# A change to a kernel

A Trainium2 kernel in raw Bass. Each change is traced through the code before it is run; then its result is given, and at the end why.

## The inputs

From the reference program:

~~~python
kernel_name = 'mk_vit_tower_d1_tok_img1024_r4_8afc2c'
~~~

The reference program's inputs, by name, type and shape:

~~~text
x: float32 [64, 3, 96, 96]
L0_tok_ln1_w: float32 [768]
L0_tok_ln1_b: float32 [768]
L0_tok_lin_w: float32 [768, 256]
L0_tok_lin_b: float32 [256]
L0_tok_ln2_w: float32 [256]
L0_tok_ln2_b: float32 [256]
L0_tok_pos_embedding: float32 [1, 37, 256]
L0_tok_cls_token: float32 [1, 1, 256]
L0_attn_Wq: float32 [256, 256]
L0_attn_bq: float32 [256]
L0_attn_Wk: float32 [256, 256]
L0_attn_bk: float32 [256]
L0_attn_Wv: float32 [256, 256]
L0_attn_bv: float32 [256]
L0_attn_Wo: float32 [256, 256]
L0_attn_bo: float32 [256]
L0_ffn_Wg: float32 [256, 1024]
L0_ffn_bg: float32 [1024]
L0_ffn_Wu: float32 [256, 1024]
L0_ffn_bu: float32 [1024]
L0_ffn_Wd: float32 [1024, 256]
L0_ffn_bd: float32 [256]
L0_ffn_Wq: float32 [256, 512]
L0_ffn_keys: float32 [4, 64, 2, 64]
L0_ffn_down_embed: float32 [1024, 256]
L0_ffn_up_embed: float32 [1024, 256]
~~~

## The kernel

This version passes the check below. Parts that the changes do not touch are left out, as marked.

~~~python
from contextlib import ExitStack
import concourse.bass as bass
from concourse import mybir
F32 = mybir.dt.float32
BF16 = mybir.dt.bfloat16
ALU = mybir.AluOpType
ACT = mybir.ActivationFunctionType
AX = mybir.AxisListType.X
B, CH, IMG, P = 64, 3, 96, 16
NP_ = (IMG // P) ** 2
S = NP_ + 1
PD = P * P * CH
D = 256
H, DK = 16, 16
G = 3
R = G * S
C = R + 1
NA = -(-B // G)
KP = PD // 128
KD = D // 128
HC = H // KD
HB = H // 4
N = B * S
NB = -(-N // 128)
F = 1024
KF = F // 128
PH, NK, RET = 4, 64, 64
NE = 1024
XR = NE // NK
T8 = 8
EPS = 1e-5
BIG = 65536.0
def late(t, n):
    return not isinstance(t, int) or t >= n
def steps(engine, body, n, ahead, behind):
    first = -ahead
    lo = 4
    hi = n - ahead
    hi -= (hi - lo) % 2
    for t in range(first, lo):
        body(t // 2, t % 2, lambda k, t=t: 0 <= t + k < n)
    with engine.Fori(lo // 2, hi // 2) as j:
        for u in (0, 1):
            body(j, u, lambda k: True)
    for t in range(hi, n + behind):
        body(t // 2, t % 2, lambda k, t=t: 0 <= t + k < n)
def tile_at(j, u, k):
    q = u + k
    return 2 * j + q, j + q // 2, q % 2
def vit_tower(nc, I, out, h1_dram):
    with ExitStack() as ctx:
        def sb(name, shape, dt=F32):
            return ctx.enter_context(nc.sbuf_tensor(name, shape, dt))
        def sem(name):
            return ctx.enter_context(nc.semaphore(name))
        ident = sb("ident", [128, 128])
        nident = sb("nident", [C, C])
        headmask = sb("headmask", [128, HC])
        lin_w = sb("lin_w", [128, KP, D])
        ln1_w = sb("ln1_w", [128, KP])
        ln1_b = sb("ln1_b", [128, KP])
        ln1_b_rep = sb("ln1_b_rep", [128, KP, C])
        lin_bias = sb("lin_bias", [C, D])
        ln2_w = sb("ln2_w", [C, D])
        pos = sb("pos", [C, D])
        pos_add = sb("pos_add", [C, D])
        wq = sb("wq", [128, KD, D])
        wk = sb("wk", [128, KD, D])
        wv = sb("wv", [128, KD, D])
        wo = sb("wo", [128, KD, D])
        bq = sb("bq", [128, KD])
# ... lines 72 to 98 left out
        rep_ready = sem("rep_ready")
        fold_ready = sem("fold_ready")
        bias_ps = sem("bias_ps")
        pos_ready = sem("pos_ready")
# ... lines 103 to 105 left out
        with ExitStack() as ca:
            def sa(name, shape, dt=F32):
                return ca.enter_context(nc.sbuf_tensor(name, shape, dt))
            def pa(name, shape):
                return ca.enter_context(nc.psum_tensor(name, shape, F32))
# ... lines 111 to 119 left out
            rstd = sa("rstd", [C, 3, 2])
            xT = sa("xT", [128, KP, C])
            y = sa("y", [C, D])
            yn = sa("yn", [C, D])
# ... lines 124 to 126 left out
            hn = sa("hn", [C, D])
            hnT = sa("hnT", [128, KD, C])
            qT = sa("qT", [128, KD, C])
            kT = sa("kT", [128, KD, C])
            qTb = sa("qTb", [128, KD, C], BF16)
            q_exp = sa("q_exp", [128, KD, HC, C])
            k_exp = sa("k_exp", [128, KD, HC, C], BF16)
            v_aug = sa("v_aug", [C, 2, H, DK + 1])
            mx = sa("mx", [C, H])
            diag = sa("diag", [C + 4, H, C], BF16)
            pT = sa("pT", [C, H, C])
            rden = sa("rden", [C, H])
            o = sa("o", [C, D])
# ... lines 140 to 142 left out
            ps_y = pa("ps_y", [128, 512])
            ps_l = pa("ps_l", [128, 512])
            ps_o = pa("ps_o", [128, 512])
            ps_s = pa("ps_s", [128, 4, 512])
            x_loaded = [ctx.enter_context(nc.semaphore(f"x_loaded{u}")) for u in (0, 1)]
# ... lines 148 to 153 left out
            ve_ready = [ctx.enter_context(nc.semaphore(f"ve_ready{k}")) for k in range(3)]
# ... lines 155 to 158 left out
            xT_ps = sem("xT_ps")
            xT_ready = sem("xT_ready")
            lin_ps = sem("lin_ps")
            y_ready = sem("y_ready")
            yn_ready = sem("yn_ready")
# ... lines 164 to 169 left out
            qk_ps = sem("qk_ps")
            v_ps = sem("v_ps")
            qk_ready = sem("qk_ready")
            qb_ready = sem("qb_ready")
            kexp_ready = sem("kexp_ready")
            qexp_ready = sem("qexp_ready")
            v_ready = sem("v_ready")
            s_ps = sem("s_ps")
            max_ready = sem("max_ready")
            diag_ready = sem("diag_ready")
            st_ps = sem("st_ps")
            p_ready = sem("p_ready")
            pv_ps = sem("pv_ps")
            rden_ready = sem("rden_ready")
            o_ready = sem("o_ready")
            oT_ps = sem("oT_ps")
            oT_ready = sem("oT_ready")
            wo_ps = sem("wo_ps")
            h1_ready = sem("h1_ready")
            block = ca.enter_context(nc.Block())
            loads_a = [
                (ident[:, :], I["ident"]), (headmask[:, :], I["headmask"]),
                (nident[:, :], I["nident"]), (mask_f[:, :], I["mask"]),
                (ln1_w[:, :], I["ln1_w"]), (ln1_b[:, :], I["ln1_b"]),
                (lin_w[:, :, :], I["lin_w"]),
                (lin_bias[:, :], I["lin_b"].to_broadcast([C, D])),
                (wq[:, :, :], I["wq"]), (wk[:, :, :], I["wk"]), (wv[:, :, :], I["wv"]),
                (wo[:, :, :], I["wo"]), (bq[:, :], I["bq"]), (bk[:, :], I["bk"]),
                (bv[:, :], I["bv"].to_broadcast([C, D])), (bo[:, :], I["bo"].to_broadcast([C, D])),
# ... lines 199 to 215 left out
            def _(sp):
                def load_x(t, j, u):
                    if late(t, 2):
                        sp.wait_ge(xn_ready, t - 1)
                    sp.dma_start(xin[:, u, :], I["x"][t, :, :]).then_inc(x_loaded[u], 16)
                def store(t, j, u):
                    sp.wait_ge(h1_ready, t + 1)
                    if isinstance(t, int) and t == NA - 1:
                        new = B - (NA - 1) * G
                        sp.dma_start(h1_dram[(B - new) * S:B * S, :],
                                     h1[R - new * S:R, u, :]).then_inc(h1_stored[u], 16)
                    else:
                        sp.dma_start(h1_dram[bass.ds(t * R, R), :], h1[0:R, u, :]).then_inc(h1_stored[u], 16)
                def body(j, u, has):
                    if has(4):
                        load_x(*tile_at(j, u, 4))
                    if has(-1):
                        store(*tile_at(j, u, -1))
# ... lines 234 to 249 left out
            def _(pool):
# ... lines 251 to 258 left out
                def make_rstd(k, t, var, dst):
                    pool.tensor_tensor(ve[:, k, :], var, eps[0:C, :], ALU.add).then_inc(ve_ready[k], 1)
                    pool.wait_ge(ve_ready[k], t + 1)
                    return pool.tensor_tensor(dst, ve[:, k, :], mhalf[0:C, :], ALU.pow)
                def body(j, u, has):
                    if has(1):
                        t, _, u1 = tile_at(j, u, 1)
                        pool.wait_ge(mv2_ready, t + 1)
                        make_rstd(1, t, mv2[:, u1, 1:2], rstd[:, 1, u1:u1 + 1]).then_inc(rstd2_ready, 1)
                    if has(3):
                        t, _, u3 = tile_at(j, u, 3)
                        pool.wait_ge(mv1_ready, t + 1)
                        make_rstd(0, t, mv1[:, u3, 1:2], rstd[:, 0, u3:u3 + 1]).then_inc(rstd1_ready, 1)
                    if has(1):
                        t, _, u1 = tile_at(j, u, 1)
                        pool.wait_ge(mv3_ready, t + 1)
                        make_rstd(2, t, mv3[:, u1, 1:2], rstd[:, 2, u1:u1 + 1]).then_inc(rstd3_ready, 1)
                    if has(0):
                        t = tile_at(j, u, 0)[0]
                        pool.wait_ge(max_ready, t + 1)
                        pool.tensor_tensor(diag[0:C, :, :],
                                           nident[:, :].unsqueeze(1).to_broadcast([C, H, C]),
                                           mx[:, :].unsqueeze(2).to_broadcast([C, H, C]),
                                           ALU.mult).then_inc(diag_ready, 1)
                    if has(1):
                        t, _, u1 = tile_at(j, u, 1)
                        pool.wait_ge(h_ready, t + 1)
                        if late(t, 2):
                            pool.wait_ge(h1_ready, t - 1)
                        pool.tensor_tensor(hb[:, u1, :], h[:, u1, :], bo[:, :], ALU.add).then_inc(hb_ready, 1)
                steps(pool, body, NA, 3, 1)
            @block.vector
            def _(dve):
                dve.wait_ge(w_a, n_loads_a)
                dve.tensor_copy(mask_b[:, :], mask_f[:, :]).then_inc(mask_ready, 1)
                dve.tensor_copy(ln1_b_rep[:, :, :],
                                ln1_b[:, :].unsqueeze(2).to_broadcast([128, KP, C])).then_inc(rep_ready, 1)
                dve.memset(v_aug[:, :, :, :], 1.0).then_inc(rep_ready, 1)
                dve.wait_ge(bias_ps, 1)
                dve.tensor_tensor(lin_bias[:, :], ps_l[0:C, 0:D], lin_bias[:, :], ALU.add).then_inc(rep_ready, 1)
                dve.tensor_tensor(lin_w[:, :, :], lin_w[:, :, :],
                                  ln1_w[:, :].unsqueeze(2).to_broadcast([128, KP, D]),
                                  ALU.mult).then_inc(fold_ready, 1)
                dve.wait_ge(w_b, n_loads_rows)
                dve.tensor_tensor(pos_add[:, :], pos_add[:, :], pos[:, :], ALU.add).then_inc(pos_ready, 1)
                dve.wait_ge(pos_ready, 1)
                dve.wait_ge(rep_ready, 3)
                def normalise(t, j, u):
                    dve.wait_ge(pv_ps, t + 1)
                    pv = ps_o[0:C, 0:H * (DK + 1)].rearrange("p (h d) -> p h d", h=H)
                    dve.reciprocal(rden[:, :], pv[:, :, DK]).then_inc(rden_ready, 1)
                    dve.wait_ge(rden_ready, t + 1)
                    dve.tensor_tensor(o[:, :].rearrange("p (h d) -> p h d", h=H), pv[:, :, 0:DK],
                                      rden[:, :].unsqueeze(2).to_broadcast([C, H, DK]),
                                      ALU.mult).then_inc(o_ready, 1)
                def row_max(t, j, u):
                    dve.wait_ge(s_ps, t + 1)
                    dve.tensor_reduce(mx[:, :], ps_s[0:C, :, 0:HB * C].rearrange("p b (h k) -> p b h k", h=HB),
                                      AX, ALU.max).then_inc(max_ready, 1)
                def residual(t, j, u):
                    dve.wait_ge(wo_ps, t + 1)
                    dve.wait_ge(hb_ready, t + 1)
                    if late(t, 2):
                        dve.wait_ge(h1_stored[u], 16 * j)
                    dve.tensor_tensor(h1[:, u, :], ps_o[0:C, 0:D], hb[:, u, :], ALU.add).then_inc(h1_ready, 1)
                def stats1(t, j, u):
                    dve.wait_ge(x_loaded[u], 16 * (j + 1))
                    dve.bn_stats(st1[:, u, 0:6], xin[:, u, 0:PD // 2])
                    if late(t, 3):
                        dve.wait_ge(st2_ready, t - 1)
                    dve.bn_stats(st1[:, u, 6:12], xin[:, u, PD // 2:PD]).then_inc(st1_ready, 1)
                def aggregate(ready, mv, st, done, t, u):
                    if isinstance(t, int):
                        dve.wait_ge(ready, t + 1)
                    dve.bn_aggr(mv[:, u, :], st[:, u, :]).then_inc(done, 1)
                def norm1(t, j, u):
                    dve.wait_ge(rstd1_ready, t + 1)
                    if late(t, 2):
                        dve.wait_ge(xT_ps, t - 1)
                        dve.wait_ge(st3_ready, t - 1)
                    dve.tensor_scalar(xn[:, u, :], xin[:, u, :], mv1[:, u, 0:1], rstd[:, 0, u:u + 1],
                                      ALU.subtract, ALU.mult).then_inc(xn_ready, 1)
                def embed(t, j, u):
                    dve.wait_ge(lin_ps, t + 1)
                    dve.tensor_tensor(y[:, :], ps_l[0:C, 0:D], lin_bias[:, :], ALU.add).then_inc(y_ready, 1)
                    dve.wait_ge(y_ready, t + 1)
                    dve.bn_stats(st2[:, u, :], y[:, :]).then_inc(st2_ready, 1)
                def layer_norm2(t, j, u):
                    if not isinstance(t, int):
                        dve.wait_ge(st1_ready, t + 3)
                    dve.wait_ge(rstd2_ready, t + 1)
                    dve.tensor_scalar(yn[:, :], y[:, :], mv2[:, u, 0:1], rstd[:, 1, u:u + 1],
                                      ALU.subtract, ALU.mult).then_inc(yn_ready, 1)
                def tokens(t, j, u):
                    dve.wait_ge(yn_ready, t + 1)
                    dve.tensor_tensor(yw[:, :], yn[:, :], ln2_w[:, :], ALU.mult).then_inc(yw_ready, 1)
                    dve.wait_ge(yw_ready, t + 1)
                    dve.tensor_tensor(h[:, u, :], yw[:, :], pos_add[:, :], ALU.add).then_inc(h_ready, 1)
                    dve.wait_ge(h_ready, t + 1)
                    dve.bn_stats(st3[:, u, :], h[:, u, :]).then_inc(st3_ready, 1)
                def norm3(t, j, u):
                    dve.wait_ge(rstd3_ready, t + 1)
                    dve.tensor_scalar(hn[:, :], h[:, u, :], mv3[:, u, 0:1], rstd[:, 2, u:u + 1],
                                      ALU.subtract, ALU.mult).then_inc(hn_ready, 1)
                def expand(t, j, u):
                    mask = headmask[:, :].unsqueeze(2).to_broadcast([128, HC, C])
                    dve.wait_ge(v_ps, t + 1)
                    dve.tensor_tensor(v_aug[:, u, :, 0:DK], ps_l[0:C, 0:D].rearrange("p (h d) -> p h d", h=H),
                                      bv[:, :].rearrange("p (h d) -> p h d", h=H), ALU.add).then_inc(v_ready, 1)
                    dve.wait_ge(qk_ready, t + 1)
                    for c in range(KD):
                        i = dve.tensor_tensor(k_exp[:, c, :, :], kT[:, c, :].unsqueeze(1).to_broadcast([128, HC, C]),
                                              mask, ALU.mult)
                    i.then_inc(kexp_ready, 1)
                    for c in range(KD):
                        i = dve.tensor_tensor(q_exp[:, c, :, :], qT[:, c, :].unsqueeze(1).to_broadcast([128, HC, C]),
                                              mask, ALU.mult)
                    i.then_inc(qexp_ready, 1)
                def body(j, u, has):
                    t1, u1 = tile_at(j, u, 1)[::2]
                    t3, u3 = tile_at(j, u, 3)[::2]
                    if has(1):
                        embed(*tile_at(j, u, 1))
                    if has(3):
                        stats1(*tile_at(j, u, 3))
                    if has(1):
                        aggregate(st2_ready, mv2, st2, mv2_ready, t1, u1)
                    if has(-1):
                        normalise(*tile_at(j, u, -1))
                    if has(1):
                        layer_norm2(*tile_at(j, u, 1))
                    if has(3):
                        aggregate(st1_ready, mv1, st1, mv1_ready, t3, u3)
                    if has(1):
                        tokens(*tile_at(j, u, 1))
                    if has(3):
                        norm1(*tile_at(j, u, 3))
                    if has(1):
                        aggregate(st3_ready, mv3, st3, mv3_ready, t1, u1)
                    if has(0):
                        row_max(*tile_at(j, u, 0))
                    if has(1):
                        norm3(*tile_at(j, u, 1))
                    if has(-1):
                        residual(*tile_at(j, u, -1))
                    if has(1):
                        expand(*tile_at(j, u, 1))
                steps(dve, body, NA, 3, 1)
            @block.scalar
            def _(act):
                def copy_xT(t, j, u):
                    act.wait_ge(xT_ps, t + 1)
                    if late(t, 1):
                        act.wait_ge(lin_ps, t)
                    act.activation(xT[:, 0:4, :], ps_x[:, 0:4 * C].rearrange("p (k c) -> p k c", k=4), ACT.Copy)
                    act.activation(xT[:, 4:KP, :], ps_y[:, 0:2 * C].rearrange("p (k c) -> p k c", k=2),
                                   ACT.Copy).then_inc(xT_ready, 1)
                def copy_oT(t, j, u):
                    act.wait_ge(oT_ps, t + 1)
                    act.activation(oT[:, :, :], ps_o[:, 0:KD * C].rearrange("p (k c) -> p k c", k=KD),
                                   ACT.Copy).then_inc(oT_ready, 1)
                def copy_hnT(t, j, u):
                    act.wait_ge(hnT_ps, t + 1)
                    act.activation(hnT[:, :, :], ps_y[:, 0:KD * C].rearrange("p (k c) -> p k c", k=KD),
                                   ACT.Copy).then_inc(hnT_ready, 1)
                def exp_scores(t, j, u):
                    act.wait_ge(st_ps, t + 1)
                    for b in range(4):
                        i = act.activation(pT[:, b * HB:(b + 1) * HB, :],
                                           ps_s[0:C, b, 0:HB * C].rearrange("p (h q) -> p h q", h=HB),
                                           ACT.Exp, scale=float(DK) ** -0.5)
                    i.then_inc(p_ready, 1)
                def copy_qk(t, j, u):
                    act.wait_ge(qk_ps, t + 1)
                    if late(t, 1):
                        act.wait_ge(qexp_ready, t)
                    for c in range(KD):
                        act.activation(kT[:, c, :], ps_x[:, (KD + c) * C:(KD + c + 1) * C], ACT.Identity,
                                       bias=bk[:, c:c + 1])
                    for c in range(KD):
                        i = act.activation(qT[:, c, :], ps_x[:, c * C:(c + 1) * C], ACT.Identity,
                                           bias=bq[:, c:c + 1])
                    i.then_inc(qk_ready, 1)
                    act.wait_ge(qk_ready, t + 1)
                    act.activation(qTb[:, :, :], qT[:, :, :], ACT.Copy).then_inc(qb_ready, 1)
                def body(j, u, has):
                    if has(-1):
                        copy_oT(*tile_at(j, u, -1))
                    if has(1):
                        copy_hnT(*tile_at(j, u, 1))
                    if has(0):
                        exp_scores(*tile_at(j, u, 0))
                    if has(1):
                        copy_qk(*tile_at(j, u, 1))
                    if has(2):
                        copy_xT(*tile_at(j, u, 2))
                for dst, src in loads_b:
                    act.dma_start(dst, src).then_inc(w_b2, 16)
                act.wait_ge(w_a, n_loads_a)
                steps(act, body, NA, 3, 1)
                act.wait_ge(w_b2, 16 * len(loads_b))
            @block.tensor
            def _(pe):
                pe.wait_ge(w_a, n_loads_a)
                pe.wait_ge(rep_ready, 1)
                for k in range(KP):
                    i = pe.matmul(ps_l[0:C, 0:D], ln1_b_rep[:, k, :], lin_w[:, k, :], start=k == 0, stop=k == KP - 1)
                i.then_inc(bias_ps, 1)
                pe.wait_ge(mask_moved, 16 * (H // HB + 1))
                def transpose_x(t, j, u):
                    pe.wait_ge(xn_ready, t + 1)
                    if late(t, 1):
                        pe.wait_ge(qk_ready, t)
                    for k in range(KP):
                        dst = ps_x[:, k * C:(k + 1) * C] if k < 4 else ps_y[:, (k - 4) * C:(k - 3) * C]
                        i = pe.transpose(dst, xn[:, u, k * 128:(k + 1) * 128], ident[0:C, 0:C])
                    i.then_inc(xT_ps, 1)
                def transpose_o(t, j, u):
                    pe.wait_ge(o_ready, t + 1)
                    for k in range(KD):
                        i = pe.transpose(ps_o[:, k * C:(k + 1) * C], o[:, k * 128:(k + 1) * 128], ident[0:C, 0:C])
                    i.then_inc(oT_ps, 1)
                def scores_for_max(t, j, u):
                    pe.wait_ge(kexp_ready, t + 1)
                    pe.wait_ge(qb_ready, t + 1)
                    if late(t, 1):
                        pe.wait_ge(p_ready, t)
                    for b in range(4):
                        c, s0 = b // 2, (b % 2) * HB
                        pe.matmul(ps_s[0:C, b, 0:HB * C], qTb[:, c, :], k_exp[:, c, s0:s0 + HB, :],
                                  start=True, stop=False)
                        i = pe.matmul(ps_s[0:C, b, 0:HB * C], mask_b[:, 0:C], mask_b[:, 2 * C:2 * C + HB * C],
                                      start=False, stop=True)
                    i.then_inc(s_ps, 1)
                def project_o(t, j, u):
                    pe.wait_ge(oT_ready, t + 1)
                    for k in range(KD):
                        i = pe.matmul(ps_o[0:C, 0:D], oT[:, k, :], wo[:, k, :], start=k == 0, stop=k == KD - 1)
                    i.then_inc(wo_ps, 1)
                def linear(t, j, u):
                    pe.wait_ge(xT_ready, t + 1)
                    if late(t, 1):
                        pe.wait_ge(v_ready, t)
                    else:
                        pe.wait_ge(fold_ready, 1)
                    for k in range(KP):
                        i = pe.matmul(ps_l[0:C, 0:D], xT[:, k, :], lin_w[:, k, :], start=k == 0, stop=k == KP - 1)
                    i.then_inc(lin_ps, 1)
                def scores(t, j, u):
                    pe.wait_ge(qexp_ready, t + 1)
                    pe.wait_ge(max_ready, t + 1)
                    for b in range(4):
                        c, s0 = b // 2, (b % 2) * HB
                        pe.matmul(ps_s[0:C, b, 0:HB * C], kT[:, c, :], q_exp[:, c, s0:s0 + HB, :],
                                  start=True, stop=False)
                def transpose_hn(t, j, u):
                    pe.wait_ge(hn_ready, t + 1)
                    for k in range(KD):
                        i = pe.transpose(ps_y[:, k * C:(k + 1) * C], hn[:, k * 128:(k + 1) * 128], ident[0:C, 0:C])
                    i.then_inc(hnT_ps, 1)
                def shift(t, j, u):
                    pe.wait_ge(diag_ready, t + 1)
                    for b in range(4):
                        i = pe.matmul(ps_s[0:C, b, 0:HB * C], sum_lhs[:, :], diag[:, b * HB:(b + 1) * HB, :],
                                      start=False, stop=True)
                    i.then_inc(st_ps, 1)
                def project_qkv(t, j, u):
                    pe.wait_ge(hnT_ready, t + 1)
                    for w, at in ((wq, 0), (wk, KD)):
                        for m in range(KD):
                            for k in range(KD):
                                i = pe.matmul(ps_x[:, (at + m) * C:(at + m + 1) * C],
                                              w[:, k, m * 128:(m + 1) * 128], hnT[:, k, :],
                                              start=k == 0, stop=k == KD - 1)
                    i.then_inc(qk_ps, 1)
                    for k in range(KD):
                        i = pe.matmul(ps_l[0:C, 0:D], hnT[:, k, :], wv[:, k, :], start=k == 0, stop=k == KD - 1)
                    i.then_inc(v_ps, 1)
                def weighted_values(t, j, u):
                    pe.wait_ge(p_ready, t + 1)
                    pe.wait_ge(v_ready, t + 1)
                    if late(t, 1):
                        pe.wait_ge(h1_ready, t)
                    for n in range(H):
                        i = pe.matmul(ps_o[0:C, n * (DK + 1):(n + 1) * (DK + 1)], pT[:, n, :],
                                      v_aug[:, u, n, :], start=True, stop=True)
                    i.then_inc(pv_ps, 1)
                def body(j, u, has):
                    if has(0):
                        scores_for_max(*tile_at(j, u, 0))
                    if has(-1):
                        transpose_o(*tile_at(j, u, -1))
                        project_o(*tile_at(j, u, -1))
                    if has(0):
                        scores(*tile_at(j, u, 0))
                    if has(1):
                        transpose_hn(*tile_at(j, u, 1))
                    if has(0):
                        shift(*tile_at(j, u, 0))
                    if has(1):
                        project_qkv(*tile_at(j, u, 1))
                    if has(2):
                        transpose_x(*tile_at(j, u, 2))
                        linear(*tile_at(j, u, 2))
                    if has(0):
                        weighted_values(*tile_at(j, u, 0))
                steps(pe, body, NA, 3, 1)
        with ExitStack() as cb:
            def sbb(name, shape, dt=F32):
                return cb.enter_context(nc.sbuf_tensor(name, shape, dt))
            def pb(name, shape):
                return cb.enter_context(nc.psum_tensor(name, shape, F32))
            hx = sbb("hx", [128, 4, D])
            hxb = sbb("hxb", [128, 2, D])
            stf = sbb("stf", [128, 2, 6])
            mvf = sbb("mvf", [128, 2, 2])
            vef = sbb("vef", [128, 1])
            rstdf = sbb("rstdf", [128, 2])
            hf = sbb("hf", [128, D])
            hfT = sbb("hfT", [128, KD, 128])
            sims = sbb("sims", [128, 2, 2, PH, NK])
            gate = sbb("gate", [128, 2, KF, 128])
            gate_t = sbb("gate_t", [128, 2, KF, 128])
            upp = sbb("upp", [128, 2, KF, 128])
            act_a = sbb("act_a", [128, KF, 128])
            hid = sbb("hid", [128, KF, 128])
            de_t = sbb("de_t", [128, NE])
            silu2 = sbb("silu2", [128, NE])
            top = sbb("top", [128, 2, PH, T8])
            grid = sbb("grid", [128, PH, T8, T8])
            best = sbb("best", [128, PH, T8])
            rel = sbb("rel", [128, PH, T8])
            erel = sbb("erel", [128, PH, T8])
            neg_m = sbb("neg_m", [128, PH])
            zsum = sbb("zsum", [128, PH])
            rz = sbb("rz", [128, PH])
            pair = sbb("pair", [128, PH, XR, NK])
            epair = sbb("epair", [128, PH, XR, NK])
            picked = sbb("picked", [128, PH])
            rest = sbb("rest", [128, PH])
            restw = sbb("restw", [128, PH])
            rest1 = sbb("rest1", [128, 1])
            coef = sbb("coef", [128, 2, NE])
            wgt = sbb("wgt", [128, NE])
            wT = sbb("wT", [128, NE // 128, 128])
            res = sbb("res", [128, 2, D])
            ps_m = pb("ps_m", [128, 512])
            ps_out = pb("ps_out", [128, 512])
            ps_e = pb("ps_e", [128, 2, 512])
            ps_g = pb("ps_g", [128, 2, 512])
            ps_u = pb("ps_u", [128, 2, 512])
            names = ("w_loaded w2_ready simw_ps simw_ready h_loaded0 h_loaded1 h_loaded2 h_loaded3 "
                     "stf_ready mvf_ready vef_ready rstdf_ready hf_ready hxb_ready hfT_ps hfT_ready "
                     "sim_ps sims_ready e_ps e_tanh gate_ps up_ps gate_ready gate_t_ready up_ready "
                     "silu_ready top_ready grid_ready best_ready rel_ready negm_ready erel_ready z_ready "
                     "rz_ready pair_ready epair_ready picked_ready act_ready hid_ready coef_step "
                     "rest_ready restw_ready rest1_ready coef_ready wgt_ready wT_ps wT_ready out_ps "
                     "res_ready stored0 stored1").split()
            q = {n: cb.enter_context(nc.semaphore("b_" + n)) for n in names}
            stored = [q["stored0"], q["stored1"]]
            h_loaded = [q[f"h_loaded{i}"] for i in range(4)]
            block = cb.enter_context(nc.Block())
            def rows_at(t):
                return N - 128 if isinstance(t, int) and t == NB - 1 else t * 128
            @block.sync
            def _(sp):
                def load_h(t, j, u):
                    if late(t, 2):
                        sp.wait_ge(q["hf_ready"], t - 1)
                        sp.wait_ge(q["hxb_ready"], t - 1)
                    sp.dma_start(hx[:, u, :], h1_dram[bass.ds(rows_at(t), 128), :]).then_inc(h_loaded[u], 16)
                def store(t, j, u):
                    sp.wait_ge(q["res_ready"], t + 1)
                    new = N - (NB - 1) * 128 if isinstance(t, int) and t == NB - 1 else 128
                    sp.dma_start(out[bass.ds(rows_at(t) + 128 - new, new), :],
                                 res[128 - new:128, u, :]).then_inc(stored[u], 16)
                def body(j, u, has):
                    if has(2):
                        load_h(*tile_at(j, u, 2))
                    if has(-1):
                        store(*tile_at(j, u, -1))
                steps(sp, body, NB, 2, 1)
                for u in (0, 1):
                    sp.wait_ge(stored[u], 16 * ((NB + 1 - u) // 2))
            @block.gpsimd
            def _(pool):
                def body(j, u, has):
                    if has(1):
                        t, tj, tu = tile_at(j, u, 1)
                        pool.wait_ge(q["mvf_ready"], t + 1)
                        pool.tensor_tensor(vef[:, :], mvf[:, tu, 1:2], eps[:, :], ALU.add).then_inc(q["vef_ready"], 1)
                        pool.wait_ge(q["vef_ready"], t + 1)
                        pool.tensor_tensor(rstdf[:, tu:tu + 1], vef[:, :], mhalf[:, :],
                                           ALU.pow).then_inc(q["rstdf_ready"], 1)
                        if late(t, 2):
                            pool.wait_ge(q["res_ready"], t - 1)
                        pool.tensor_tensor(hxb[:, tu, :], hx[:, tu, :], bd[:, :], ALU.add).then_inc(q["hxb_ready"], 1)
                steps(pool, body, NB, 2, 1)
            @block.vector
            def _(dve):
                dve.tensor_scalar(bg_half[:, :], bg[:, :], 0.5, None, ALU.mult).then_inc(q["w2_ready"], 1)
                dve.wait_ge(q["simw_ps"], 1)
                dve.tensor_copy(simw[:, :, :], ps_g[:, :, :]).then_inc(q["simw_ready"], 1)
                def stats(t, j, u):
                    dve.wait_ge(h_loaded[u], 16 * (j + 1))
                    dve.bn_stats(stf[:, u, :], hx[:, u, :]).then_inc(q["stf_ready"], 1)
                def aggregate(t, j, u):
                    if isinstance(t, int):
                        dve.wait_ge(q["stf_ready"], t + 1)
                    dve.bn_aggr(mvf[:, u, :], stf[:, u, :]).then_inc(q["mvf_ready"], 1)
                def norm(t, j, u):
                    dve.wait_ge(q["rstdf_ready"], t + 1)
                    if late(t, 1):
                        dve.wait_ge(q["hfT_ps"], t)
                    dve.tensor_scalar(hf[:, :], hx[:, u, :], mvf[:, u, 0:1], rstdf[:, u:u + 1],
                                      ALU.subtract, ALU.mult).then_inc(q["hf_ready"], 1)
                def expert_silu(t, j, u):
                    if not isinstance(t, int):
                        dve.wait_ge(q["stf_ready"], t + 2)
                    dve.wait_ge(q["sims_ready"], t + 1)
                    if late(t, 1):
                        dve.wait_ge(q["wgt_ready"], t)
                    dve.wait_ge(q["e_tanh"], t + 1)
                    dve.scalar_tensor_tensor(silu2[:, :], de_t[:, :], 1.0, ps_e[:, :, :].rearrange("p a b -> p (a b)"),
                                             ALU.add, ALU.mult).then_inc(q["silu_ready"], 1)
                def top_keys(t, j, u):
                    for p in range(2):
                        for n in range(PH):
                            i = dve.max(top[:, p, n, :], sims[:, u, p, n, :])
                    i.then_inc(q["top_ready"], 1)
                def top_pairs(t, j, u):
                    dve.wait_ge(q["top_ready"], t + 1)
                    dve.tensor_tensor(grid[:, :, :, :],
                                      top[:, 0, :, :].unsqueeze(3).to_broadcast([128, PH, T8, T8]),
                                      top[:, 1, :, :].unsqueeze(2).to_broadcast([128, PH, T8, T8]),
                                      ALU.add).then_inc(q["grid_ready"], 1)
                def best_pairs(t, j, u):
                    for n in range(PH):
                        i = dve.max(best[:, n, :], grid[:, n, :, :].rearrange("p a b -> p (a b)"))
                    i.then_inc(q["best_ready"], 1)
                def relative(t, j, u):
                    dve.wait_ge(q["best_ready"], t + 1)
                    dve.tensor_scalar(neg_m[:, :], best[:, :, 0], -1.0, None, ALU.mult).then_inc(q["negm_ready"], 1)
                    dve.tensor_tensor(rel[:, :, :], best[:, :, :],
                                      best[:, :, 0:1].to_broadcast([128, PH, T8]),
                                      ALU.subtract).then_inc(q["rel_ready"], 1)
                def normaliser(t, j, u):
                    dve.wait_ge(q["erel_ready"], t + 1)
                    dve.tensor_reduce(zsum[:, :], erel[:, :, :], AX, ALU.add).then_inc(q["z_ready"], 1)
                    dve.wait_ge(q["z_ready"], t + 1)
                    dve.reciprocal(rz[:, :], zsum[:, :]).then_inc(q["rz_ready"], 1)
                def pair_sums(t, j, u, n):
                    if n == 2:
                        dve.wait_ge(q["grid_ready"], t + 1)
                    dve.tensor_tensor(pair[:, n, :, :],
                                      sims[:, u, 0, n, 0:XR].unsqueeze(2).to_broadcast([128, XR, NK]),
                                      sims[:, u, 1, n, :].unsqueeze(1).to_broadcast([128, XR, NK]),
                                      ALU.add).then_inc(q["pair_ready"], 1)
                def pick(t, j, u, n):
                    dve.wait_ge(q["epair_ready"], PH * t + n + 1)
                    dve.scalar_tensor_tensor(pair[:, n, :, :].rearrange("p a b -> p (a b)"),
                                             pair[:, n, :, :].rearrange("p a b -> p (a b)"), best[:, n, T8 - 1:T8],
                                             epair[:, n, :, :].rearrange("p a b -> p (a b)"),
                                             ALU.is_ge, ALU.mult, accum_out=picked[:, n:n + 1]).then_inc(q["picked_ready"], 1)
                def combine(t, j, u, n):
                    dve.wait_ge(q["picked_ready"], PH * t + n + 1)
                    flat = pair[:, n, :, :].rearrange("p a b -> p (a b)")
                    if n == 0:
                        dve.wait_ge(q["rz_ready"], t + 1)
                        dve.tensor_scalar(coef[:, 0, :], flat, rz[:, 0:1], None, ALU.mult).then_inc(q["coef_step"], 1)
                    else:
                        dve.wait_ge(q["coef_step"], PH * t + n)
                        dve.scalar_tensor_tensor(coef[:, n % 2, :], flat, rz[:, n:n + 1], coef[:, 1 - n % 2, :],
                                                 ALU.mult, ALU.add).then_inc(q["coef_step"], 1)
                def rest_of(t, j, u):
                    dve.wait_ge(q["picked_ready"], PH * t + PH)
                    dve.tensor_tensor(rest[:, :], zsum[:, :], picked[:, :], ALU.subtract).then_inc(q["rest_ready"], 1)
                    dve.wait_ge(q["rest_ready"], t + 1)
                    dve.tensor_tensor(restw[:, :], rest[:, :], rz[:, :], ALU.mult).then_inc(q["restw_ready"], 1)
                    dve.wait_ge(q["restw_ready"], t + 1)
                    dve.tensor_reduce(rest1[:, :], restw[:, :], AX, ALU.add).then_inc(q["rest1_ready"], 1)
# ... lines 740 to 748 left out
                def mlp_a(t, j, u):
                    dve.wait_ge(q["gate_t_ready"], t + 1)
                    dve.scalar_tensor_tensor(act_a[:, :, :], gate_t[:, u, :, :], 1.0, gate[:, u, :, :],
                                             ALU.add, ALU.mult).then_inc(q["act_ready"], 1)
                def mlp_b(t, j, u):
                    dve.wait_ge(q["act_ready"], t + 1)
                    dve.wait_ge(q["up_ready"], t + 1)
                    if late(t, 1):
                        dve.wait_ge(q["out_ps"], t)
                    dve.scalar_tensor_tensor(hid[:, :, :], act_a[:, :, :], 0.5, upp[:, u, :, :],
                                             ALU.mult, ALU.mult).then_inc(q["hid_ready"], 1)
                def result(t, j, u):
                    dve.wait_ge(q["hxb_ready"], t + 1)
                    dve.wait_ge(q["out_ps"], t + 1)
                    if late(t, 2):
                        dve.wait_ge(stored[u], 16 * j)
                    dve.tensor_tensor(res[:, u, :], ps_out[:, 0:D], hxb[:, u, :], ALU.add).then_inc(q["res_ready"], 1)
                def body(j, u, has):
                    now, nxt, prv = tile_at(j, u, 0), tile_at(j, u, 1), tile_at(j, u, -1)
                    if has(1):
                        stats(*nxt)
                    if has(0):
                        expert_silu(*now)
                    if has(1):
                        aggregate(*nxt)
                    if has(0):
                        top_keys(*now)
                    if has(1):
                        norm(*nxt)
                    if has(0):
                        pair_sums(*now, 0)
                        top_pairs(*now)
                        pair_sums(*now, 1)
                        pair_sums(*now, 2)
                        best_pairs(*now)
                        relative(*now)
                        pair_sums(*now, 3)
                        mlp_a(*now)
                    if has(-1):
                        result(*prv)
                    if has(0):
                        mlp_b(*now)
                        normaliser(*now)
                        pick(*now, 0)
                        pick(*now, 1)
                        combine(*now, 0)
                        pick(*now, 2)
                        combine(*now, 1)
                        pick(*now, 3)
                        combine(*now, 2)
                        rest_of(*now)
                        combine(*now, 3)
                        weights(*now)
                steps(dve, body, NB, 2, 1)
            @block.scalar
            def _(act):
                act.wait_ge(q["w2_ready"], 1)
                def front(t, j, u):
                    act.wait_ge(q["hfT_ps"], t + 1)
                    act.activation(hfT[:, :, :], ps_m[:, 0:D].rearrange("p (k c) -> p k c", k=KD),
                                   ACT.Copy).then_inc(q["hfT_ready"], 1)
                    act.wait_ge(q["sim_ps"], t + 1)
                    act.activation(sims[:, u, :, :, :].rearrange("p a b c -> p (a b c)"), ps_m[:, :],
                                   ACT.Copy).then_inc(q["sims_ready"], 1)
# ... lines 813 to 825 left out
                def expert_tanh(t, j, u):
                    act.wait_ge(q["e_ps"], t + 1)
                    if late(t, 1):
                        act.wait_ge(q["silu_ready"], t)
                    act.activation(de_t[:, :], ps_e[:, :, :].rearrange("p a b -> p (a b)"), ACT.Tanh,
                                   scale=0.5).then_inc(q["e_tanh"], 1)
                def exps(t, j, u):
                    act.wait_ge(q["rel_ready"], t + 1)
                    act.activation(erel[:, :, :], rel[:, :, :], ACT.Exp).then_inc(q["erel_ready"], 1)
                    act.wait_ge(q["negm_ready"], t + 1)
                    for n in range(PH):
                        act.wait_ge(q["pair_ready"], PH * t + n + 1)
                        act.activation(epair[:, n, :, :], pair[:, n, :, :], ACT.Exp,
                                       bias=neg_m[:, n:n + 1]).then_inc(q["epair_ready"], 1)
                def copy_wT(t, j, u):
                    act.wait_ge(q["wT_ps"], t + 1)
                    if late(t, 1):
                        act.wait_ge(q["out_ps"], t)
                    act.activation(wT[:, :, :].rearrange("p a b -> p (a b)"),
                                   ps_g[:, :, :].rearrange("p a b -> p (a b)"), ACT.Copy).then_inc(q["wT_ready"], 1)
                def body(j, u, has):
                    now, nxt = tile_at(j, u, 0), tile_at(j, u, 1)
                    if has(1):
                        front(*nxt)
                    if has(0):
                        exps(*now)
                    if has(1):
                        expert_tanh(*nxt)
                        gate_up(*nxt)
                    if has(0):
                        copy_wT(*now)
                steps(act, body, NB, 2, 1)
            @block.tensor
            def _(pe):
                for k in range(KD):
                    for n in range(2 * PH):
                        i = pe.matmul(ps_g[:, k, n * NK:(n + 1) * NK], wqf[:, n, k * 128:(k + 1) * 128],
                                      keys[:, n, :], start=True, stop=True)
                i.then_inc(q["simw_ps"], 1)
                pe.wait_ge(q["simw_ready"], 1)
                def transpose_h(t, j, u):
                    pe.wait_ge(q["hf_ready"], t + 1)
                    if late(t, 1):
                        pe.wait_ge(q["sims_ready"], t)
                    for k in range(KD):
                        i = pe.transpose(ps_m[:, k * 128:(k + 1) * 128], hf[:, k * 128:(k + 1) * 128], ident[:, :])
                    i.then_inc(q["hfT_ps"], 1)
                def similarities(t, j, u):
                    pe.wait_ge(q["hfT_ready"], t + 1)
                    for k in range(KD):
                        i = pe.matmul(ps_m[:, :], hfT[:, k, :], simw[:, k, :], start=k == 0, stop=k == KD - 1)
                    i.then_inc(q["sim_ps"], 1)
                def experts(t, j, u):
                    if late(t, 1):
                        pe.wait_ge(q["silu_ready"], t)
                    for b in range(2):
                        for k in range(KD):
                            i = pe.matmul(ps_e[:, b, :], hfT[:, k, :], down[:, k, b * 512:(b + 1) * 512],
                                          start=k == 0, stop=k == KD - 1)
                    i.then_inc(q["e_ps"], 1)
                def gate_up(t, j, u):
                    if late(t, 2):
                        pe.wait_ge(q["wT_ready"], t - 1)
                    for ps, w, done in ((ps_g, wg, q["gate_ps"]), (ps_u, wu, q["up_ps"])):
                        if ps is ps_u and late(t, 1):
                            pe.wait_ge(q["up_ready"], t)
                        for m in range(KF):
# ... lines 893 to 897 left out
                def mlp_out(t, j, u):
                    pe.wait_ge(q["hid_ready"], t + 1)
                    if late(t, 1):
                        pe.wait_ge(q["res_ready"], t)
                    for m in range(KF):
                        pe.matmul(ps_out[:, 0:D], hid[:, m, :], wd[:, m, :], start=m == 0, stop=False)
                def transpose_w(t, j, u, has_next):
                    pe.wait_ge(q["wgt_ready"], t + 1)
                    if has_next:
                        pe.wait_ge(q["gate_ready"], t + 2)
                    for m in range(NE // 128):
                        i = pe.transpose(ps_g[:, m // 4, (m % 4) * 128:(m % 4 + 1) * 128],
                                         wgt[:, m * 128:(m + 1) * 128], ident[:, :])
                    i.then_inc(q["wT_ps"], 1)
                def experts_out(t, j, u):
                    pe.wait_ge(q["wT_ready"], t + 1)
                    for m in range(NE // 128):
                        i = pe.matmul(ps_out[:, 0:D], wT[:, m, :], up[:, m, :], start=False, stop=m == NE // 128 - 1)
                    i.then_inc(q["out_ps"], 1)
                def body(j, u, has):
                    now, nxt = tile_at(j, u, 0), tile_at(j, u, 1)
                    if has(1):
                        transpose_h(*nxt)
                        similarities(*nxt)
                        experts(*nxt)
                        gate_up(*nxt)
                    if has(0):
                        mlp_out(*now)
                        transpose_w(*now, has(1))
                        experts_out(*now)
                steps(pe, body, NB, 2, 1)
_WEIGHTS = None
def kernel(**inputs):
# ... lines 931 to 934 left out
    def rows(w):
        return np.ascontiguousarray(w.reshape(-1, 128, w.shape[1]).transpose(1, 0, 2))
    def cols(b):
        return np.ascontiguousarray(b.reshape(-1, 128).T)
# ... lines 939 to 951 left out
    mask = np.concatenate([
        np.concatenate([ones, image_q]), np.concatenate([ones, image]),
        np.tile(np.concatenate([far, near_k]), (1, HB)), np.tile(np.concatenate([far, near_q]), (1, HB)),
    ], axis=1)
    feeds = {
        "x": x,
        "ident": np.eye(128, dtype=np.float32),
        "nident": -np.eye(C, dtype=np.float32),
        "headmask": np.kron(np.eye(HC, dtype=np.float32), np.ones((DK, 1), np.float32)),
        "mask": mask,
        "ln1_w": cols(a["tok_ln1_w"]), "ln1_b": cols(a["tok_ln1_b"]),
        "lin_w": rows(a["tok_lin_w"]), "lin_b": a["tok_lin_b"][None],
        "ln2_w": a["tok_ln2_w"][None], "ln2_b": a["tok_ln2_b"][None],
        "cls": a["tok_cls_token"][0], "pos": a["tok_pos_embedding"][0],
        "wq": rows(a["attn_Wq"].T), "wk": rows(a["attn_Wk"].T), "wv": rows(a["attn_Wv"].T),
        "wo": rows(a["attn_Wo"].T),
        "bq": cols(a["attn_bq"]), "bk": cols(a["attn_bk"]),
# ... lines 969 to 977 left out
    args = {k[3:]: nc.dram_tensor(k, v.shape, F32, kind="ExternalInput").ap() for k, v in feeds.items()}
    out = nc.dram_tensor("out", (N, D), F32, kind="ExternalOutput").ap()
    h1_dram = nc.dram_tensor("h1_dram", (N, D), F32, kind="Internal").ap()
# ... lines 981 to 984 left out
~~~

## The check

Each version is built for the chip and then run in the instruction-level simulator with its race detector on. The run must end, and the outputs must be finite and agree with the reference within bounds. A version can fail by a data race, a semaphore race, a deadlock, NaN or inf, wrong values, a read of memory that it has not written, or a refusal by the build. The simulator fills memory that was never written with NaN and refuses most reads of bytes that still belong to an earlier tile.

## Change 1, to the kernel above

~~~diff
--- before.py
+++ after.py
@@ -444,14 +444,14 @@
                 def body(j, u, has):
                     if has(-1):
                         copy_oT(*tile_at(j, u, -1))
-                    if has(1):
-                        copy_hnT(*tile_at(j, u, 1))
-                    if has(0):
-                        exp_scores(*tile_at(j, u, 0))
-                    if has(1):
-                        copy_qk(*tile_at(j, u, 1))
                     if has(2):
                         copy_xT(*tile_at(j, u, 2))
+                    if has(1):
+                        copy_hnT(*tile_at(j, u, 1))
+                    if has(0):
+                        exp_scores(*tile_at(j, u, 0))
+                    if has(1):
+                        copy_qk(*tile_at(j, u, 1))
                 for dst, src in loads_b:
                     act.dma_start(dst, src).then_inc(w_b2, 16)
                 act.wait_ge(w_a, n_loads_a)
@@ -495,15 +495,6 @@
                     for k in range(KD):
                         i = pe.matmul(ps_o[0:C, 0:D], oT[:, k, :], wo[:, k, :], start=k == 0, stop=k == KD - 1)
                     i.then_inc(wo_ps, 1)
-                def linear(t, j, u):
-                    pe.wait_ge(xT_ready, t + 1)
-                    if late(t, 1):
-                        pe.wait_ge(v_ready, t)
-                    else:
-                        pe.wait_ge(fold_ready, 1)
-                    for k in range(KP):
-                        i = pe.matmul(ps_l[0:C, 0:D], xT[:, k, :], lin_w[:, k, :], start=k == 0, stop=k == KP - 1)
-                    i.then_inc(lin_ps, 1)
                 def scores(t, j, u):
                     pe.wait_ge(qexp_ready, t + 1)
                     pe.wait_ge(max_ready, t + 1)
@@ -524,44 +515,63 @@
                     i.then_inc(st_ps, 1)
                 def project_qkv(t, j, u):
                     pe.wait_ge(hnT_ready, t + 1)
-                    for w, at in ((wq, 0), (wk, KD)):
+                    for k in range(KD):
+                        i = pe.matmul(ps_l[0:C, 0:D], hnT[:, k, :], wv[:, k, :], start=k == 0, stop=k == KD - 1)
+                    i.then_inc(v_ps, 1)
+                    for w, at in ((wk, KD), (wq, 0)):
                         for m in range(KD):
                             for k in range(KD):
                                 i = pe.matmul(ps_x[:, (at + m) * C:(at + m + 1) * C],
                                               w[:, k, m * 128:(m + 1) * 128], hnT[:, k, :],
                                               start=k == 0, stop=k == KD - 1)
                     i.then_inc(qk_ps, 1)
-                    for k in range(KD):
-                        i = pe.matmul(ps_l[0:C, 0:D], hnT[:, k, :], wv[:, k, :], start=k == 0, stop=k == KD - 1)
-                    i.then_inc(v_ps, 1)
-                def weighted_values(t, j, u):
-                    pe.wait_ge(p_ready, t + 1)
-                    pe.wait_ge(v_ready, t + 1)
-                    if late(t, 1):
-                        pe.wait_ge(h1_ready, t)
-                    for n in range(H):
-                        i = pe.matmul(ps_o[0:C, n * (DK + 1):(n + 1) * (DK + 1)], pT[:, n, :],
-                                      v_aug[:, u, n, :], start=True, stop=True)
-                    i.then_inc(pv_ps, 1)
+                def linear(t, k):
+                    if k == 0:
+                        pe.wait_ge(xT_ready, t + 1)
+                        if late(t, 1):
+                            pe.wait_ge(v_ready, t)
+                        else:
+                            pe.wait_ge(fold_ready, 1)
+                    i = pe.matmul(ps_l[0:C, 0:D], xT[:, k, :], lin_w[:, k, :], start=k == 0, stop=k == KP - 1)
+                    if k == KP - 1:
+                        i.then_inc(lin_ps, 1)
+                def weighted_values(t, u, n):
+                    if n == 0:
+                        pe.wait_ge(p_ready, t + 1)
+                        pe.wait_ge(v_ready, t + 1)
+                        if late(t, 1):
+                            pe.wait_ge(h1_ready, t)
+                    i = pe.matmul(ps_o[0:C, n * (DK + 1):(n + 1) * (DK + 1)], pT[:, n, :],
+                                  v_aug[:, u, n, :], start=True, stop=True)
+                    if n == H - 1:
+                        i.then_inc(pv_ps, 1)
                 def body(j, u, has):
                     if has(0):
                         scores_for_max(*tile_at(j, u, 0))
                     if has(-1):
                         transpose_o(*tile_at(j, u, -1))
-                        project_o(*tile_at(j, u, -1))
-                    if has(0):
-                        scores(*tile_at(j, u, 0))
-                    if has(1):
-                        transpose_hn(*tile_at(j, u, 1))
-                    if has(0):
-                        shift(*tile_at(j, u, 0))
-                    if has(1):
-                        project_qkv(*tile_at(j, u, 1))
                     if has(2):
                         transpose_x(*tile_at(j, u, 2))
-                        linear(*tile_at(j, u, 2))
-                    if has(0):
-                        weighted_values(*tile_at(j, u, 0))
+                    if has(-1):
+                        project_o(*tile_at(j, u, -1))
+                    if has(0):
+                        scores(*tile_at(j, u, 0))
+                    if has(1):
+                        transpose_hn(*tile_at(j, u, 1))
+                    if has(0):
+                        shift(*tile_at(j, u, 0))
+                    if has(1):
+                        project_qkv(*tile_at(j, u, 1))
+                    t0, t2 = tile_at(j, u, 0)[0], tile_at(j, u, 2)[0]
+                    n = 0
+                    for k in range(KP):
+                        if has(2):
+                            linear(t2, k)
+                        m = 2 if k < 3 else 3
+                        while has(0) and (n < H if k == KP - 1 else m):
+                            weighted_values(t0, u, n)
+                            n += 1
+                            m -= 1
                 steps(pe, body, NA, 3, 1)
         with ExitStack() as cb:
             def sbb(name, shape, dt=F32):
~~~

### Trace

1. The hunks, in order.
- Hunk 1, ScalarE `body`: `copy_xT` (tile s+2) moves from last to second place, ahead of `copy_hnT`, `exp_scores`, `copy_qk`. It touches ps_x, ps_y, xT, `xT_ps`, `lin_ps`, `xT_ready`.
- Hunk 2: the old `linear(t, j, u)` is removed.
- Hunk 3a, `project_qkv`: the V matmuls into ps_l and `v_ps` come first, then K, then Q into ps_x, then `qk_ps`.
- Hunk 3b: `linear(t, k)` and `weighted_values(t, u, n)` issue one matmul per call. They touch ps_l, ps_o, `xT_ready`, `v_ready`, `fold_ready`, `p_ready`, `h1_ready`, `lin_ps`, `pv_ps`.
- Hunk 3c, TensorE `body`: `transpose_x` (tile s+2) moves between `transpose_o` and `project_o`; `linear` and `weighted_values` are interleaved at the end.

2. Constants. C = 112, KP = 6, KD = 2, H = 16, NA = 22. `steps` runs s = -3..3 unrolled, hi = 19 - (15 % 2) = 18, the `Fori` covers s = 4..17, and the tail s = 18..22. New TensorE order in step s: scores_for_max(s), transpose_o(s-1), transpose_x(s+2), project_o(s-1), scores(s), transpose_hn(s+1), shift(s), project_qkv(s+1), linear(s+2) mixed with weighted_values(s). New ScalarE order: copy_oT(s-1), copy_xT(s+2), copy_hnT(s+1), exp_scores(s), copy_qk(s+1).

3. Waits lost with the removed blocks. The old `linear` held `xT_ready >= t+1` and `v_ready >= t` or `fold_ready >= 1`; all reappear under `k == 0`. The three waits of `weighted_values` reappear under `n == 0`. `lin_ps` and `pv_ps` still rise once per tile, on the last matmul, and the Trainium skill's "PSUM — Partial Sum Buffer" states that matmuls start and complete in program order.

4. The interleave count. k = 0, 1, 2 issue two heads each (n reaches 6), k = 3, 4 issue three each (n reaches 12), k = 5 runs `n < H` to 16. All 16 heads are issued. The `start=True` matmuls go to ps_o and the open linear group sits in ps_l; each is `[128, 512]` fp32, a whole bank, so the cleared bits are not those of the linear group. `u` is the slot of tile s, matching `v_aug[:, u, n, :]`.

5. Does the earlier `transpose_x` deadlock? Its waits are unchanged: `pe.wait_ge(xn_ready, t + 1)` and, for t >= 1, `pe.wait_ge(qk_ready, t)`. `qk_ready` reaches t when `copy_qk(t-1)` is done. `transpose_x(t)` runs in step t-2; `project_qkv(t-1)` runs in the same step t-2. In the old order `project_qkv` came before `transpose_x`. In the new order it comes after. Run by hand from the start:
- s = -3, TensorE: has(2) gives tile -1, false; nothing is issued.
- s = -2: transpose_x(0) waits for `xn_ready >= 1`, given by `norm1(0)` in VectorE step -3; `late(0, 1)` is false. `xT_ps` = 1. ScalarE copy_xT(0) runs, `xT_ready` = 1. linear(0) waits for `fold_ready >= 1`, then `lin_ps` = 1.
- s = -1: has(0) and has(-1) are false, so the first TensorE item is transpose_x(1). `xn_ready >= 2` comes from `norm1(1)` in VectorE step -2, where `late(1, 2)` is false. Then `late(1, 1)` is true: `pe.wait_ge(qk_ready, 1)`.

6. Who raises `qk_ready` to 1? The only increment is `i.then_inc(qk_ready, 1)` in `copy_qk`, behind `act.wait_ge(qk_ps, t + 1)`; for tile 0 that is `qk_ps >= 1`. The only increment of `qk_ps` is `i.then_inc(qk_ps, 1)` in `project_qkv`, and project_qkv(0) stands in TensorE step -1 after transpose_x(1). TensorE blocks on a value that needs one of its own later instructions. ScalarE closes the cycle a second way: in step -1 its first item is copy_xT(1), with `act.wait_ge(xT_ps, 2)`, which needs transpose_x(1), and copy_qk(0) is queued behind it. State at the stop: `xT_ps` = 1, `qk_ps` = 0, `qk_ready` = 0, `lin_ps` = 1. VectorE step -1 proceeds through embed(0) to norm3(0), then `expand(0)` stops at `dve.wait_ge(v_ps, 1)`. GpSimd and SyncE stop behind it. The cycle holds on every schedule, and a middle trip has the same form: at s = 10, transpose_x(12) needs `qk_ready >= 12`, which needs project_qkv(11) later in that step.

7. Is `xn_ready` in step -1 of VectorE a further block? norm1(2) waits for `xT_ps >= 1` and `st3_ready >= 1`; both are met, the second by tokens(0) just before it. That wait passes and changes nothing in step 6.

8. Does a race come before the stop? Executed on TensorE: the bias matmuls into ps_l, transpose_x(0), linear(0). Executed on ScalarE: copy_xT(0). These are the same instructions, in the same order and with the same waits as in old step -2: copy_xT(0) is behind `xT_ps >= 1`; linear(0) is behind `xT_ready >= 1` and `fold_ready >= 1`, where `fold_ready` rises on the VectorE instruction that follows the read of ps_l; embed(0) is behind `lin_ps >= 1`. The moved accesses that could conflict all belong to step -1 or later and sit behind the blocked waits, so none executes.

9. Remaining places, briefly.
- V first in `project_qkv(s+1)`: ps_l was last read by embed(s+1); `hnT_ready >= s+2` follows copy_hnT, transpose_hn, norm3 and so embed of that tile. Closed by that chain.
- linear(s+2) over ps_l: `v_ready >= s+2` follows expand(s+1)'s read. It comes after project_qkv(s+1), so no cycle there.
- ps_y: transpose_hn(s+1) now follows transpose_x(s+2) with only `hn_ready` in front. copy_xT(s+2) reads `ps_y[:, 0:2 * C]`; project_o waits for `oT_ready`, which precedes copy_xT on ScalarE. No printed wait orders the overwrite after that read: a possible race, first at s = -1, beyond the stop.
- Q and K in ps_x: `hnT_ready` follows copy_xT on ScalarE in queue order; also beyond the stop.
- The build: no tensor, semaphore or operand is added, the matmul operands are those of the old code, `tile_at(j, u, 2)[0]` is the same expression as before, and `late` accepts either kind of t. The PSUM allocation of ps_x is in lines left out; the change does not alter it.

10. Weighing. The cycle of step 6 is certain on every schedule and is met at s = -1, the second tile's transpose, on printed lines alone. The ps_y race of step 9 is only possible after that point and should never execute. The forecast is a deadlock: TensorE stopped at `qk_ready >= 1`, ScalarE at `xT_ps >= 2`.

Verdict before the run: it deadlocks (chance of passing: 2 in 100).

### Result

The version deadlocked.

~~~text
DeadlockException: Deadlock detected!
simulate(): machine quiescent with 64 timeline(s) still parked — deadlock:
  core 0 I-1114: parked on SemWait { wait: SyncWait { sync_type: semaphore, id: 143, ant_name: Some("qk_ready"), wait_mode: sem_ge_imm, wait_value: Some(1), wait_reg: None }, receive_overhead_ns: 29 }
  core 0 I-200: parked on SemWait { wait: SyncWait { sync_type: semaphore, id: 120, ant_name: Some("mv2_ready"), wait_mode: sem_ge_imm, wait_value: Some(2), wait_reg: None }, receive_overhead_ns: 35 }
~~~

## Trying a fix

Steps 5 and 6 found it: `qk_ready` value 1 is TensorE's wait in `transpose_x(1)`; `mv2_ready` value 2 is GpSimd's for tile 1, behind stopped VectorE. The wait must name tile t-2. Step 9's unordered `ps_y` overwrite then becomes reachable and needs `xT_ready`.

~~~diff
--- before.py
+++ after.py
@@ -468,6 +468,6 @@
                 def transpose_x(t, j, u):
                     pe.wait_ge(xn_ready, t + 1)
-                    if late(t, 1):
-                        pe.wait_ge(qk_ready, t)
+                    if late(t, 2):
+                        pe.wait_ge(qk_ready, t - 1)
                     for k in range(KP):
                         dst = ps_x[:, k * C:(k + 1) * C] if k < 4 else ps_y[:, (k - 4) * C:(k - 3) * C]
@@ -505,4 +505,6 @@
                 def transpose_hn(t, j, u):
                     pe.wait_ge(hn_ready, t + 1)
+                    if not isinstance(t, int) or t < NA - 1:
+                        pe.wait_ge(xT_ready, t + 2)
                     for k in range(KD):
                         i = pe.transpose(ps_y[:, k * C:(k + 1) * C], hn[:, k * 128:(k + 1) * 128], ident[0:C, 0:C])
~~~

In step s, `qk_ready >= s + 1` comes from `copy_qk(s)` one step earlier, so the cycle is gone. `xT_ready >= s + 3` comes from `copy_xT(s+2)`, which needs only the earlier `transpose_x(s+2)` and `linear(s+1)`; it guards `ps_y` before `transpose_hn` and `ps_x` before `project_qkv`. Tile 21 skips that wait, since no tile 22 exists. For tile 1, `linear(0)` already waited for `copy_xT(0)`. An ordering hidden in left-out lines is the remaining risk. Chance of passing: 90 in 100.

The patched version passed the check.

The run confirms that the version with both edits ends and passes; neither hunk was tested alone, and the patched version was not run on a chip. The changed `qk_ready` wait removes the cycle, and the `xT_ready` wait orders `ps_y`. That second wait also holds `shift(s)` until `copy_xT(s+2)` is done, since `shift` stands behind `transpose_hn` on TensorE. The forecast's "needs only" is false: `copy_xT(s+2)` also follows `copy_oT(s-1)` in ScalarE's queue, which needs `transpose_o(s-1)`, earlier on TensorE, so no cycle arises. The `qk_ready` wait adds no order: `scores_for_max` already waited for `qb_ready`.

## Why change 1 failed

The rule comes from the code: a wait cannot be met by an increment that depends on a later instruction of the same engine. Before the change `project_qkv` stood ahead of `transpose_x`. For `ps_y` the rule is that an overwrite must be ordered after its last reader, by a wait of its own or through a chain of earlier waits; the old `linear` waited for `xT_ready` before the next `transpose_hn`.

A chip would hang too (not run); the Trainium skill's "Debugging Trainium Hangs" names unsatisfiable semaphore waits as a cause of hangs.

The trace in hindsight. Steps 5 and 6 decided it, and they hold. Step 8's doubt is settled: the run reported a deadlock, not a race, before the stop. Step 9's second fault, the unordered overwrite of `ps_y` by `transpose_hn`, is closed in the patched version by the `xT_ready` wait; no run showed the race itself. Step 9's remark on the allocation of `ps_x` rested on left-out lines, without effect on the verdict.

To carry over. When a stage moves earlier in an engine's software-pipelined `body`, recount each of its kept waits and check that the increment meeting it does not depend on an instruction now later on the same engine. Then check that PSUM regions it shares with other stages are still ordered against their readers.
